# A change to a kernel

A Trainium2 kernel in raw Bass. Each change is traced through the code before it is run; then its result is given, and at the end why.

## The inputs

From the reference program:

~~~python
kernel_name = 'mk_decoder_preln_d1_seqx_r4_a7e439'
~~~

The reference program's inputs, by name, type and shape:

~~~text
x: float32 [4, 512, 512]
itok_BxS_13_99985: int32 [4, 512]
ctx_2048: float32 [4, 512, 512]
L0_attn_Wqk: float32 [512, 512]
L0_attn_bqk: float32 [512]
L0_attn_Wv: float32 [512, 512]
L0_attn_bv: float32 [512]
L0_attn_Wu: float32 [512, 512]
L0_attn_bu: float32 [512]
L0_attn_Wo: float32 [512, 512]
L0_attn_bo: float32 [512]
L0_attn_ln_g: float32 [512]
L0_attn_ln_b: float32 [512]
L0_ffn_W_up: float32 [2048, 512]
L0_ffn_W_gate: float32 [2048, 512]
L0_ffn_W_down: float32 [512, 2048]
~~~

## The kernel

This version passes the check below. Parts that the changes do not touch are left out, as marked.

~~~python
from contextlib import ExitStack
import numpy as np
import concourse.bass as bass
from concourse import mybir
ALU = mybir.AluOpType
ACT = mybir.ActivationFunctionType
AX = mybir.AxisListType
F32 = mybir.dt.float32
F16 = mybir.dt.float16
BF16 = mybir.dt.bfloat16
I32 = mybir.dt.int32
P = 128
B, S, D = 4, 512, 512
FF = 2048
K = D // P
T = S // P
NT = B * T
# ... lines 18 to 20 left out
STEPS = NT + E - 1
C = FF // P
# ... lines 23 to 26 left out
PARTS = ((0, 0), (1, 0), (0, 1))
READ = (0, 1, 2, 3, 5, 6, 7)
def decoder(nc, x, itok, ctx_w, Wqk, bqk, Wv, bv, Wu, bu, Wo, bo, ln_g, ln_b, W_up, W_gate, W_down, out):
# ... lines 30 to 37 left out
    att_v = [w.rearrange("(k p) n -> p k n", p=P) for w in (Wqk, Wv, Wu, Wo)]
# ... lines 39 to 43 left out
    x1_dram = nc.dram_tensor("sorted_residual", (NT * P, D + 3), F32, kind="Internal").ap()
    x1_v = x1_dram.rearrange("(c p) d -> p c d", p=P)
    rows = sb("rows", [P, NT, D + 3])
    w_att = sb("w_att", [P, 4, 2, K, D], F16)
# ... lines 48 to 50 left out
    nrm = sb("nrm", [P, T, D])
# ... lines 52 to 72 left out
    tok = sb("tok", [P, NT], I32)
    tokf = sb("tokf", [P, NT])
    last = sb("last", [P, E])
    base = sb("base", [P, E])
    pos_f = sb("pos_f", [P, NT])
    pos = sb("pos", [P, NT], I32)
# ... lines 79 to 88 left out
    xT = late[:, 0].bitcast(F16).rearrange("p (i k s) -> p i k s", i=2, k=K)
    a32 = late[:, 1, 0:2 * D].rearrange("p (i d) -> p i d", i=2)
    kvm = late[:, 1, 2 * D:3 * D].rearrange("p (k e) -> p k e", k=K)
    head_mask = late[:, 1, 3 * D:4 * D].rearrange("p (k e) -> p k e", k=K)
    rt = region[:, 5, 0, 0:(3 * E + 1 + E) * NT].rearrange("p (e c) -> p e c", c=NT)
    ge, member, before = rt[:, 0:E + 1], rt[:, E + 1:2 * E + 1], rt[:, 2 * E + 1:3 * E + 1]
    scan = region[:, 5, 1, 0:2 * E * NT].rearrange("p (i e c) -> p i e c", i=2, e=E)
    qT, kk, vv, uT, on = [region[:, i] for i in range(5)]
# ... lines 97 to 100 left out
    sorted_T = w_att[:].rearrange("p a b c d -> p (a b c d)")
    x3T = w_att
    att_slot = [stage[:, 0], stage[:, 1], on, n2[:, :, :]]
    out_slot = [w_moe[:, 0].rearrange("p a b c -> p (a b c)").bitcast(F32).rearrange("p (t d) -> p t d", t=T)[:, t] for t in range(T)]
    unit_slot = [stage[:, 0], stage[:, 1], nrm[:, :, :]]
    xs_slot = [n2[:, i] for i in range(3)]
    sv = w_moe[:, E - 1, 0, 0].bitcast(F32)[:, 0:9 * STEPS].rearrange("p (i j) -> p i j", j=STEPS)
    x_half = n2[:].rearrange("p t d -> p (t d)").bitcast(F16).rearrange("p (h n) -> p h n", h=2)
    x_turned = xT.rearrange("p i k (t s) -> p i (k t) s", s=P)
    half_out = x_half.rearrange("p h (k t s) -> p h t k s", k=K, t=T)
    nrm_blocks = nrm[:].rearrange("p t (k s) -> p t k s", s=P)
# ... lines 112 to 114 left out
    H = S // 2
    x3_flat = nrm[:].rearrange("p a d -> p (a d)")
    x3_part = x3_flat.rearrange("p (n s) -> p n s", s=H)
    x3h = stage[:, 1].rearrange("p a d -> p (a d)").bitcast(F16)[:, 0:2 * 7 * H].rearrange("p (h n) -> p h n", h=2)
    x3S = [w_att[:, 2 * i:2 * i + 2].rearrange("p a b c d -> p (a b c d)")[:, 0:2 * 7 * 2 * H] for i in range(2)]
# ... lines 120 to 122 left out
    sums_stage = stage[:, 0].rearrange("p a d -> p (a d)").bitcast(BF16).rearrange("p (j c n) -> p j c n", j=2, c=C // 2)
    top, bottom = slice(0, C // 2), slice(C // 2, C)
    A11, A12, A21, A22 = [[tern[j][:, c, k] for j in range(2)] for c in (top, bottom) for k in (slice(0, D // 2), slice(D // 2, D))]
    S1, S2, S3, S4 = [sums_late[:, 0, j] for j in range(2)], [sums_late[:, 1, j] for j in range(2)], A21, [sums_stage[:, j] for j in range(2)]
    u11, u21, u12, u22 = [n2[:, i] for i in range(4)]
    g11, g21, g12, g22 = tmp[:, 0], tmp[:, 1], tmpA[:, 0], tmpA[:, 1]
# ... lines 129 to 134 stand in the diff
        att_in3 stage_in0 stage_in1 scattered xs_in0 xs_in1 xs_in2 unit_in0 unit_in1 unit_in2
        out_done0 out_done1 out_done2 out_done3
# ... lines 137 to 143 stand in the diff
        x3_stat x3_aggr x3_norm x3_sum x3_hi x3_lo x3_hi_in x3_lo_in up_sums gate_sums
        up_mm up_copy up_add up_act gate_mm gate_copy gate_add hid_mul hid_hi hid_lo down_mm out_made""".split()
    s = {n: sem(n) for n in names}
    def wait_apart(eng, name, value):
        if not isinstance(value, int):
            eng.lower_val(value)
        eng.wait_ge(s["started"], 1)
        eng.wait_ge(s[name], value)
    block = es.enter_context(nc.Block())
    @block.sync
    def _(sp):
# ... lines 155 to 164 stand in the diff
        sp.dma_start(resid[:, T:NT], x_v[:, T:NT]).then_inc(s["x_rest"], 16)
        def expert_weights(b):
            sp.dma_start(stage[:, 0], ctx_v[:, bass.ds(b, 1)].rearrange("p a r d -> p (a r) d")).then_inc(
                s["stage_in0"], 16)
# ... lines 169 to 174 stand in the diff
                expert_weights(b)
                sp.wait_ge(s["w_lo"], 2)
                summed_unit(b, 0, 1)
            else:
                sp.wait_ge(s["abs_done"], 3 * b - 1)
                expert_weights(b)
                sp.wait_ge(s["abs_done"], 3 * b)
# ... lines 182 to 198 stand in the diff
                s[f"unit_in{j}"], 16)
        def sorted_tile(i):
            sp.dma_start(rows[:, i], x1_v[:, i]).then_inc(s[f"xs_in{i % 3}"], 16)
        sp.wait_ge(s["abs_done"], 3 * B - 1)
        unit(0, 0)
        sp.wait_ge(s["abs_done"], 3 * B)
# ... lines 205 to 221 stand in the diff
            for h in range(2):
                sp.wait_ge(s["x3_lo" if h else "x3_hi"], 2 * b + p + 1)
                sp.dma_start_transpose(out=x3S_in[b % 2][:, h, :, p * P:(p + 1) * P], in_=x3h[:, h]).then_inc(
                    s["x3_lo_in" if h else "x3_hi_in"], 16)
        sp.wait_ge(s["z_mm"], 11)
        for b in range(B):
            if b == 1:
                sp.wait_ge(s["z_mm"], STEPS)
            elif b > 1:
                sp.wait_ge(s["gate_mm"], 7 * T * (b - 1))
            for p in range(2):
                x3_turned(b, p)
        for t in range(T):
            sp.wait_ge(s[f"out_done{t}"], 16 * B)
    @block.gpsimd
    def _(pool):
# ... lines 238 to 245 left out
        def late_constants():
            pool.memset(head_mask[:, :, :], 1.0).then_inc(s["pool_const"], 1)
            pool.wait_ge(s["pool_const"], 4)
            hm = head_mask[:].rearrange("p k (j e) -> p k j e", e=HD)
# ... lines 250 to 257 left out
            pool.iota(row_id.rearrange("p n o -> p (n o)"), pattern=[[P, NT]], base=0, channel_multiplier=1).then_inc(s["starts_made"], 1)
        def rsqrt(i, aggr, wait, tiles, done, k):
            wait_apart(pool, aggr, wait)
            pool.tensor_scalar(ve[i][:, tiles], mv[i][:, tiles, 1], LN_EPS, 0.0, ALU.add, ALU.add).then_inc(s[done], 1)
            pool.wait_ge(s[done], 2 * k + 1)
            pool.tensor_tensor(rs[i][:, tiles], ve[i][:, tiles], halfs[:, tiles], ALU.pow).then_inc(s[done], 1)
        def rsqrt_tile(i, aggr, n0, t, done):
            rsqrt(i, aggr, n0 + t + 1, slice(t, t + 1), done, t)
# ... lines 266 to 277 left out
        def batch(b):
            pool.wait_ge(s["x_norm"], T * b + T)
# ... lines 280 to 282 left out
            if b < B - 1:
                rsqrt(0, "x_aggr", T * b + 2 * T, slice(0, T), "rs1", b)
# ... lines 285 to 289 left out
            if b < B - 1:
                rsqrt(1, "o_aggr", T * b + T, slice(0, T), "rs_o", b)
# ... lines 292 to 298 left out
        def step_tables():
# ... lines 300 to 305 left out
            for e in range(1, E):
                made_by(pool.tensor_scalar(last[:, e:e + 1], base[:, e:e + 1], float(NT * P - 1), float(P * e - P + 1),
                                           ALU.min, ALU.add))
            def count_of(dst, src, bounds):
                for n, bound in enumerate(bounds):
                    made_by(pool.tensor_scalar(part[n], src, bound, 0.0, ALU.is_ge, ALU.add))
                made_by(pool.tensor_tensor(dst, part[0], part[1], ALU.add))
                made_by(pool.tensor_tensor(dst, dst, part[2], ALU.add))
            count_of(expert, at, [last[:, e:e + 1] for e in range(1, E)])
            made_by(pool.tensor_scalar(tile, expert, -float(P), 0.0, ALU.mult, ALU.add))
# ... lines 316 to 318 left out
            made_by(pool.tensor_tensor(own[:, :], of_row, expert, ALU.subtract))
            made_by(pool.tensor_scalar(own[:, :], own[:, :], 0.0, CTX_SCALE ** -2, ALU.is_equal, ALU.mult))
            count_of(t4, tile, [float(S * m) for m in range(1, B)])
            made_by(pool.tensor_scalar(t4, t4, float(2 * K * S - S), 0.0, ALU.mult, ALU.add))
            made_by(pool.tensor_tensor(t4, t4, tile, ALU.add))
            made_by(pool.tensor_scalar(row, tile, 1.0 / P, 0.0, ALU.mult, ALU.add))
# ... lines 325 to 327 left out
        for t in range(T):
            rsqrt_tile(0, "x_aggr", 0, t, "rs1_first")
# ... lines 330 to 342 left out
        def third_rsqrt(k):
            rsqrt(0, "x3_aggr", 2 * k + 2, slice(2 * (k % 2), 2 * (k % 2) + 2), "rs3", k)
        def x3_lo(k):
# ... lines 346 to 348 left out
            pool.tensor_tensor(x3h[:, 1], x3_flat[:, 0:7 * H], x3h[:, 0], ALU.subtract).then_inc(s["x3_lo"], 1)
# ... lines 350 to 354 left out
        def hid_lo(n, q, u, g):
            pool.wait_ge(s["hid_hi"], 4 * n + q + 1)
            pool.tensor_tensor(hid[:, u, 1].rearrange("p q s -> p (q s)"), g, hid[:, u, 0].rearrange("p q s -> p (q s)"),
                               ALU.subtract).then_inc(s["hid_lo"], 1)
# ... lines 359 to 363 left out
        def group(b, t):
            n = T * b + t
            if n < NT - 1:
# ... lines 367 to 370 left out
            if n < NT - 1:
# ... lines 372 to 377 left out
        for b in range(B):
            for t in range(T):
                group(b, t)
        send_out(B - 1)
    @block.scalar
    def _(act):
# ... lines 384 to 390 stand in the diff
            if first:
                act.wait_ge(s["w_lo"], 4)
            else:
                act.wait_ge(s["half_hi_in"], 16 * (b1 - 1))
            act.activation(half_out[:, 0], nrm_blocks, ACT.Copy).then_inc(s["half_hi"], 1)
        def split(m):
            act.wait_ge(s[f"att_in{m}"], 16)
            act.activation(w_att[:, m, 0], att_slot[m], ACT.Copy).then_inc(s["w_hi"], 1)
# ... lines 399 to 402 left out
        def affine(b, k):
# ... lines 404 to 406 left out
            act.activation(tmpA[:, k % 2], tr[k % 2][:, :], ACT.Identity, bias=cols[:, 3, k:k + 1],
# ... lines 408 to 411 left out
        def v_act(b, t):
            act.wait_ge(s["v_bias"], T * b + t + 1)
            act.activation(vv[:, t], vv[:, t], ACT.Silu).then_inc(s["v_act"], 1)
# ... lines 415 to 419 left out
        def batch(b, first, last):
            for m in range(K):
                act.wait_ge(s["q_mm"], K * b + m + 1)
                if not first or m >= 2:
                    act.wait_ge(s["q_elu"], K * b + m - 1)
                act.activation(tmp[:, m % 2], acc[m % 2][:, :], ACT.Exp, bias=cols[:, 0, m:m + 1]).then_inc(s["q_exp"], 1)
            if first:
                split(2)
                for t in range(T):
                    v_act(b, t)
            else:
# ... lines 431 to 437 left out
                gated_hi(b - 1, 1)
                v_act(b, 0)
                affine(b - 1, 3)
                gated_hi(b - 1, 2)
                v_act(b, 1)
                gated_hi(b - 1, 3)
# ... lines 444 to 450 stand in the diff
                if not first and t == 1:
                    ctx_hi(b, 2)
            if first:
                ctx_hi(b, 0)
            if last:
                return
            magnitudes(b, 0)
            act.wait_ge(s["a_mul"], K * b)
            for m in range(K):
                u_act(b, m)
                if first and m < 3:
                    ctx_hi(b, m + 1)
                elif not first and m == 0:
                    ctx_hi(b, 3)
                if m == (2 if first else 0):
                    half_hi(b + 1, first)
                if first and m == 0:
                    split(3)
                elif not first and m == 2:
# ... lines 470 to 474 left out
        def u_act(b, m):
            act.wait_ge(s["u_mm"], K * b + m + 1)
            act.activation(uT[:, m], acc[m % 2][:, :], ACT.Silu, bias=cols[:, 1, m:m + 1]).then_inc(s["u_act"], 1)
# ... lines 478 to 481 left out
                act.activation(on[:, t], o_ps[t % 2][:, :], ACT.Copy).then_inc(s["o_copy"], 1)
        def unit_copies(g, j):
            for r in range(T):
                act.wait_ge(s["unit_mm"], T * (3 * g + j) + r + 1)
                if j < 2:
                    dst, src = tern[j][:, bass.ds(T * g + r, 1)].rearrange("p a n -> p (a n)"), q_ps[r][:, :]
# ... lines 488 to 496 stand in the diff
        with act.Fori(1, B - 1) as b:
            batch(b, False, False)
        batch(B - 1, False, True)
        ctx_hi(B - 1, 3)
        magnitudes(B - 1, 0)
        act.wait_ge(s["a_mul"], K * (B - 1))
        o_copies(B - 1)
        magnitudes(B - 1, 1)
        u_act(B - 1, 0)
        magnitudes(B - 1, 2)
        u_act(B - 1, 1)
        u_act(B - 1, 2)
# ... lines 509 to 512 left out
        u_act(B - 1, 3)
# ... lines 514 to 517 left out
        unit_copies(0, 0)
        unit_copies(0, 1)
        def xs_hi(i):
            act.wait_ge(s["tx_mm"], i + 1)
# ... lines 522 to 524 left out
            act.wait_ge(s["x3_sum"], 4 * k + 4)
            if k > 0:
                act.wait_ge(s["x3_hi_in"], 16 * k)
            act.activation(x3h[:, 0], x3_flat[:, 0:7 * H], ACT.Copy).then_inc(s["x3_hi"], 1)
        def expert_step(i):
            act.wait_ge(s["z_mm"], i + 1)
            act.wait_ge(s["h_mul"], i)
# ... lines 532 to 539 stand in the diff
            if i in (12, 15):
                x3_hi((i - 12) // 3)
        xs_hi(0)
        unit_copies(0, 2)
        for i in range(STEPS):
            expert_step(i)
        def silu(n, q, dst, src):
            act.activation(dst, src, ACT.Silu, scale=qs[:, 0:1]).then_inc(s["up_act"], 1)
# ... lines 548 to 578 left out
        hid_hi(NT - 1, 3, 2, g12)
    @block.vector
    def _(dve):
# ... lines 582 to 586 left out
        def normalise(i, dst, src, t, done):
            dve.tensor_scalar(dst, src, mv[i][:, t, 0:1], rs[i][:, t:t + 1], ALU.subtract, ALU.mult).then_inc(s[done], 1)
        def x_tile(n):
            return resid[:, bass.ds(n, 1)].rearrange("p a d -> p (a d)")
        def first_stats(b1, tiles=range(T)):
            for t in tiles:
                tile_stats(0, t, x_tile(T * b1 + t), "x_stat")
            if tiles[-1] == T - 1:
                for t in range(T):
                    aggregate(0, t, "x_stat", T * b1 + T, "x_aggr")
        def first_norm(b1, first):
            dve.wait_ge(s["rs1"], 2 * b1)
            if first:
                dve.wait_ge(s["t1_mm"], T)
            else:
                dve.wait_ge(s["half_lo"], b1 - 1)
            for t in range(T):
                normalise(0, nrm[:, t], x_tile(T * b1 + t), t, "x_norm")
        def half_lo(b1, first):
            dve.wait_ge(s["half_hi"], b1)
            if not first:
# ... lines 608 to 619 stand in the diff
        step = [0]
        def route(ins):
            step[0] += 1
            ins.then_inc(s["route_step"], 1)
            dve.wait_ge(s["route_step"], step[0])
        def routing_members():
            dve.wait_ge(s["tok_in"], 16)
# ... lines 627 to 633 left out
            route(dve.tensor_tensor(member[:, :, :], ge[:, 0:E], ge[:, 1:E + 1], ALU.subtract))
        def routing_starts():
            dve.wait_ge(s["route_mm"], 2)
            route(dve.tensor_copy(scan[:, 0], kv_ps[:, 0:E * NT].rearrange("p (e c) -> p e c", e=E)))
            dve.tensor_tensor(before[:, :, :], kv_ps[:, E * NT:2 * E * NT].rearrange("p (e c) -> p e c", e=E),
                              scan[:, 0], ALU.subtract).then_inc(s["route_read"], 1)
            dve.wait_ge(s["route_read"], 1)
            a, d = 0, 1
            while d < NT:
                dve.tensor_copy(scan[:, 1 - a, :, 0:d], scan[:, a, :, 0:d]).then_inc(s["route_step"], 1)
                step[0] += 1
                route(dve.tensor_tensor(scan[:, 1 - a, :, d:NT], scan[:, a, :, d:NT], scan[:, a, :, 0:NT - d], ALU.add))
                a, d = 1 - a, 2 * d
            count = scan[:, a, :, NT - 1]
# ... lines 648 to 650 left out
            assert d == NT and a == 0
        def routing_positions():
# ... lines 653 to 658 left out
            route(dve.tensor_tensor(before[:, :, :], ge[:, 0:E], member[:, :, :], ALU.mult))
            route(dve.tensor_reduce(pos_f[:, :], before[:, :, :].rearrange("p e c -> p c e"), AX.X, ALU.add))
            dve.tensor_copy(pos[:, :], pos_f[:, :]).then_inc(s["route_pos"], 1)
        def first_tile(t):
            wait_apart(dve, f"x_first{t}", 16)
            tile_stats(0, t, x_tile(t), "x_stat")
            aggregate(0, t, "x_stat", t + 1, "x_aggr")
        def first_tile_norm(t):
            dve.wait_ge(s["rs1_first"], 2 * t + 2)
            normalise(0, nrm[:, t], x_tile(t), t, "x_norm")
        first_tile(0)
# ... lines 670 to 680 stand in the diff
            if k == 0:
                dve.wait_ge(s["route_pos"], 1)
            if last:
                dve.wait_ge(s["u_act"], K * b + k + 1)
            elif k == 0:
                dve.wait_ge(s["u_act"], K * b + K)
# ... lines 687 to 689 left out
            dve.tensor_tensor(a32[:, k % 2], tmpA[:, k % 2], uT[:, k], ALU.mult).then_inc(s["a_mul"], 1)
        def gated_lo(b, k):
            dve.wait_ge(s["a_hi"], K * b + k + 1)
            dve.tensor_tensor(aT[:, 1, k], a32[:, k % 2], aT[:, 0, k], ALU.subtract).then_inc(s["a_lo"], 1)
        def v_bias(b, t):
            dve.wait_ge(s["v_mm"], T * b + t + 1)
            dve.tensor_tensor(vv[:, t], acc[t % 2][:, :], bv_bc[:, :], ALU.add).then_inc(s["v_bias"], 1)
# ... lines 697 to 706 left out
        def residual(b, t):
            dve.wait_ge(s["wo_mm"], T * b + t + 1)
            dve.wait_ge(s["bias_added"], T * b + t + 1)
            dve.tensor_tensor(x_tile(T * b + t), acc[t % 2][:, :], x_tile(T * b + t), ALU.add).then_inc(s["x1_done"], 1)
# ... lines 711 to 721 left out
        def ctx_lo(b, k):
# ... lines 723 to 725 left out
            dve.scalar_tensor_tensor(out=lo, in0=prep[:, :], scalar=CTX_SCALE, in1=hi, op0=ALU.mult,
                                     op1=ALU.subtract).then_inc(s["ctx_lo"], 1)
        def q_elu(b, m):
            dve.wait_ge(s["q_exp"], K * b + m + 1)
            dve.tensor_scalar(tmp[:, m % 2], tmp[:, m % 2], 1.0, -1.0, ALU.min, ALU.add).then_inc(s["q_clip"], 1)
            dve.wait_ge(s["q_clip"], K * b + m + 1)
# ... lines 732 to 750 stand in the diff
                for t in range(T):
                    v_bias(b, t)
                routing_starts()
                ctx_lo(b, 0)
                dve.wait_ge(s["x_rest"], 16)
            else:
# ... lines 757 to 775 left out
                if not last:
                    first_norm(b + 1, False)
# ... lines 778 to 781 left out
            if first:
                first_stats(b + 1)
                ctx_lo(b, 1)
                split(3)
                ctx_lo(b, 2)
                first_norm(b + 1, True)
            ctx_lo(b, 3)
            if not last:
                half_lo(b + 1, first)
# ... lines 791 to 805 left out
        def two_signs(j, second):
            if second:
                dve.tensor_scalar(signs[:, j % 2, 1], unit_slot[j], thr[:, 1, j:j + 1], -1.0, ALU.is_lt,
                                  ALU.mult).then_inc(s["sign_b"], 1)
                return
            dve.wait_ge(s[f"unit_in{j}"], 16)
            if j < 2:
                dve.wait_ge(s["o_mm" if j else "u_mm"], NT)
# ... lines 814 to 816 left out
        def negative(i):
            q, g, j = i + 3, 1 + i // 3, i % 3
            dve.wait_ge(s[f"unit_in{j}"], 16 * (g + 1))
            dve.wait_ge(s["unit_mm"], T * (q - 1))
            dve.tensor_scalar(signs[:, q % 2, 0], unit_slot[j], thr[:, 1, j:j + 1], None, ALU.is_lt).then_inc(s["sign_a"], 1)
        def signed(i):
            q, j = i + 3, i % 3
            dve.wait_ge(s["sign_a"], q + 1)
            dve.scalar_tensor_tensor(out=signs[:, q % 2, 1], in0=unit_slot[j], scalar=thr[:, 0, j:j + 1],
                                     in1=signs[:, q % 2, 0], op0=ALU.is_gt, op1=ALU.subtract).then_inc(s["sign_b"], 1)
# ... lines 827 to 845 left out
        dve.tensor_scalar(qs[:, :], prep[:, 0:3], 1.0 / (FF * D), Q_EPS, ALU.mult, ALU.add).then_inc(s["scale_step"], 1)
        dve.wait_ge(s["scale_step"], 2)
        dve.tensor_scalar(thr[:, 0], qs[:, :], 0.5, None, ALU.mult).then_inc(s["scale_step"], 1)
        dve.tensor_scalar(thr[:, 1], qs[:, :], -0.5, None, ALU.mult).then_inc(s["scale_step"], 1)
        dve.tensor_tensor(hk[:, 1:2], qs[:, 0:1], qs[:, 1:2], ALU.mult).then_inc(s["scale_step"], 1)
        dve.wait_ge(s["scale_step"], 5)
        dve.tensor_scalar(hk[:, 1:2], hk[:, 1:2], qs[:, 2:3], HID_SCALE, ALU.mult, ALU.mult).then_inc(s["scale_step"], 1)
        dve.reciprocal(hk[:, 0:1], qs[:, 0:1]).then_inc(s["scale_step"], 1)
        dve.wait_ge(s["scale_step"], 7)
        dve.tensor_scalar(hk[:, 0:1], hk[:, 0:1], 1.0 / HID_SCALE, None, ALU.mult).then_inc(s["scale_step"], 1)
# ... lines 856 to 867 left out
        def xs_norm(i):
            dve.wait_ge(s[f"xs_in{i % 3}"], 16 * (i // 3 + 1))
            if i >= 3:
                dve.wait_ge(s["tx_mm"], i - 2)
            dve.tensor_scalar(xs_slot[i % 3], x_tile(i), row_mean[:, i], row_root[:, i], ALU.subtract, ALU.mult).then_inc(
                s["xs_norm"], 1)
        def xs_lo(i):
            dve.wait_ge(s["xs_hi"], i + 1)
            hi, lo = (x3T[:, i // T, h, :, (i % T) * P:(i % T + 1) * P] for h in range(2))
            dve.tensor_tensor(lo, tx_ps.rearrange("p (k s) -> p k s", k=K), hi, ALU.subtract).then_inc(s["xs_lo"], 1)
        def y_add(i):
            tile = dve.value_load(step_tile[0:1, i:i + 1], min_val=0, max_val=NT - 1)
            dve.wait_ge(s["y_mm"], i + 1)
            dve.wait_ge(s["y_evac"], i)
            dve.scalar_tensor_tensor(out=x_tile(tile), in0=y_ps[:, :], scalar=own[:, i:i + 1], in1=x_tile(tile),
                                     op0=ALU.mult, op1=ALU.add).then_inc(s["y_evac"], 1)
# ... lines 884 to 889 left out
        def x3_normalise(k):
# ... lines 891 to 895 left out
            normalise(0, nrm[:, 0], left, 2 * p, "x3_norm")
            normalise(0, x3_part[:, 7], right[:, 0:H], 2 * p + 1, "x3_norm")
            normalise(0, x3_part[:, 2], right[:, H:S], 2 * p + 1, "x3_norm")
        def x3_sums(k):
            def less(dst, a, b):
                dve.tensor_tensor(x3_part[:, dst], x3_part[:, a], x3_part[:, b], ALU.subtract).then_inc(s["x3_sum"], 1)
# ... lines 902 to 907 left out
            less(6, 1, 5)
        def weight_sum(j, n):
            done = "gate_sums" if j else "up_sums"
            dst, a, b, op = ((S1, A21, A22, ALU.add), (S3, A11, A21, ALU.subtract), (S2, S1, A11, ALU.subtract),
                             (S4, A12, S2, ALU.subtract))[n]
            if n > 0:
# ... lines 914 to 921 stand in the diff
            if i + 1 < NT:
                xs_lo(i + 1)
            if i + 2 < NT:
                xs_norm(i + 2)
            if i > 0:
                y_add(i - 1)
            if i in (11, 14):
# ... lines 929 to 936 stand in the diff
                dve.wait_ge(s["y_evac"], i)
                x3_stats(i - 9)
            if i == 11:
                dve.wait_ge(s["unit_copy"], 12 * T)
                weight_sum(0, 0)
                weight_sum(1, 0)
# ... lines 943 to 947 left out
                weight_sum(1, 2)
            if i == 16:
                x3_stats(2)
            if i == 17:
                weight_sum(0, 3)
                weight_sum(1, 3)
# ... lines 954 to 960 stand in the diff
            for t, part in zip(tiles, parts):
                dve.wait_ge(s["down_mm"], part)
                if b > 0:
                    dve.wait_ge(s[f"out_done{t}"], 16 * b)
                dve.scalar_tensor_tensor(out=out_slot[t], in0=ffy_ps[t][:, :], scalar=hk[:, 1:2],
                                         in1=x_tile(T * b + t), op0=ALU.mult, op1=ALU.add).then_inc(s["out_made"], 1)
        def gated(n, q, u, g):
            dve.wait_ge(s["up_act"], 4 * n + q + 1)
            dve.scalar_tensor_tensor(out=g, in0=u, scalar=hk[:, 0:1], in1=g, op0=ALU.mult, op1=ALU.mult).then_inc(
                s["hid_mul"], 1)
        def hid_lo(n, q, u, g):
            dve.wait_ge(s["hid_hi"], 4 * n + q + 1)
            dve.tensor_tensor(hid[:, u, 1].rearrange("p q s -> p (q s)"), g, hid[:, u, 0].rearrange("p q s -> p (q s)"),
                              ALU.subtract).then_inc(s["hid_lo"], 1)
        def group(b, t):
            n = T * b + t
            ends = n == NT - 1
# ... lines 978 to 1042 left out
        finish(B - 1, range(T), [4 * NT - 3 + i for i in range(T)])
    @block.tensor
    def _(pe):
        def transposes(dst, src):
            for i in range(4):
                mm = pe.transpose(dst[:, i * P:(i + 1) * P], src(i), ident[:, :])
            return mm
        def partial(dst, lhs, rhs, pairs, chunks, start, stop):
            steps = [(i, j, k) for k in chunks for i, j in pairs]
            for n, step in enumerate(steps):
                mm = pe.matmul(dst, lhs(*step), rhs(*step), start=(start and n == 0), stop=(stop and n == len(steps) - 1))
            return mm
        ones_b = ones[:, :].bitcast(BF16)
        def keep_busy(bank, n):
            for i in range(n):
                pe.matmul(bank[:, 0:P], ones_b[:, 0:P], ones_b[:, P:2 * P], start=True, stop=True)
        def product(dst, lhs, rhs):
            return partial(dst, lhs, rhs, PARTS, range(K), True, True)
# ... lines 1061 to 1069 stand in the diff
        def head_norm(b, last, chunks):
            pe.wait_ge(s["o_norm"], T * b + T)
            for k in chunks:
                if k < 2:
                    pe.wait_ge(s["k_copy"], T * b + 3 + k)
                else:
                    pe.wait_ge(s["n_aff"], K * b + k - 1)
                transposes(tr[k % 2], lambda t: on[:, t, k * P:(k + 1) * P]).then_inc(s["tn_mm"], 1)
        def project(b, bank_free):
            pe.wait_ge(s["w_lo"], 4)
            if bank_free is not None:
                pe.wait_ge(s["a_lo"], K * b + K)
            for t in range(T):
                if t < 2:
                    if bank_free is not None:
                        pe.wait_ge(s["v_bias"], bank_free + t)
                    else:
                        pe.wait_ge(s["u_act"], K * b + 3 + t)
                else:
                    pe.wait_ge(s["x1_done"], T * b + t - 1)
                cut = slice(t * P, (t + 1) * P)
                dst = acc[t % 2][:, :]
                lhs, rhs = lambda i, j, k: aT[:, i, k, cut], lambda i, j, k: w_att[:, 3, j, k]
                if bank_free is None and t == 0:
                    for k in range(K):
                        pe.wait_ge(s["a_lo"], K * b + k + 1)
                        mm = partial(dst, lhs, rhs, PARTS, [k], k == 0, k == K - 1)
                    mm.then_inc(s["wo_mm"], 1)
                else:
                    product(dst, lhs, rhs).then_inc(s["wo_mm"], 1)
        def u_part(b, m, first):
            if m < 2:
                if first:
                    pe.wait_ge(s["v_bias"], 3 + m)
                else:
                    pe.wait_ge(s["x1_done"], T * (b - 1) + 3 + m)
            else:
                pe.wait_ge(s["u_act"], K * b + m - 1)
# ... lines 1108 to 1138 stand in the diff
            if first:
                routing_sums()
            else:
                head_norm(b - 1, False, (0, 1))
            pe.wait_ge(s["w_lo"], 2)
            for t in range(T):
                if t < 2:
# ... lines 1146 to 1148 left out
                cut = slice(t * P, (t + 1) * P)
                product(acc[t % 2][:, :], lambda i, j, k: xT[:, i, k, cut],
                        lambda i, j, k: w_att[:, 1, j, k]).then_inc(s["v_mm"], 1)
# ... lines 1152 to 1156 left out
            for t in range(T):
                if t < 2:
                    if first:
                        pe.wait_ge(s["x_lo"], 3 + t)
# ... lines 1161 to 1164 left out
                transposes(tr[t % 2], lambda k: qT[:, k, t * P:(t + 1) * P]).then_inc(s["tk_mm"], 1)
# ... lines 1166 to 1170 left out
            pe.wait_ge(s["w_lo"], 3)
            if last:
                ctx_part(b, 3)
            else:
                for m in range(K):
                    u_part(b, m, first)
                    if first and m < 3:
                        ctx_part(b, m + 1)
                    elif not first and m == 0:
# ... lines 1180 to 1194 stand in the diff
                        pe.wait_ge(s["o_copy"], T * (b - 1) + 3 + t)
# ... lines 1196 to 1201 stand in the diff
        def routing_sums():
            pe.wait_ge(s["route_step"], E + 3)
            pe.wait_ge(s["pool_const"], 3)
            flat = member[:, :, :].rearrange("p e c -> p (e c)")
            n = E * NT
            pe.matmul(kv_ps[:, 0:n], ones[:, :], flat, start=True, stop=True).then_inc(s["route_mm"], 1)
            pe.matmul(kv_ps[:, n:2 * n], tri[:, :], flat, start=True, stop=True).then_inc(s["route_mm"], 1)
        def unit_transposes(g, j):
            u = 3 * g + j
            pe.wait_ge(s["sign_b"], u + 1)
            for r in range(T):
                if u > 0:
                    pe.wait_ge(s["unit_copy"], T * (u - 1) + r + 1)
                for q in range(T):
                    cut = slice(q * P, (q + 1) * P)
                    for h in range(2) if u < 3 else (1,):
                        mm = pe.matmul(q_ps[r][:, cut], signs[:, u % 2, h, r, cut], ident_b[:, :],
                                       start=(h == 0 or u >= 3), stop=(h == 1))
                mm.then_inc(s["unit_mm"], 1)
        pe.wait_ge(s["pool_const"], 1)
        keep_busy(kv_ps, 46)
        pe.wait_ge(s["ident_made"], 1)
        first_norm()
        keep_busy(kv_ps, 16)
# ... lines 1226 to 1240 left out
        pe.wait_ge(s["o_copy"], NT)
        unit_transposes(0, 0)
        keep_busy(ps[3], 84)
        unit_transposes(0, 1)
        keep_busy(ps[3], 16)
        def xs_transpose(i):
            pe.wait_ge(s["xs_norm"], i + 1)
            pe.wait_ge(s["xs_lo"], i)
            transposes(tx_ps, lambda k: xs_slot[i % 3][:, k * P:(k + 1) * P]).then_inc(s["tx_mm"], 1)
# ... lines 1250 to 1255 left out
        def first(i, e, off):
            w = weights_of(e)
            pe.wait_ge(s["xs_lo"], min(i, NT - 1) + 1)
            pe.wait_ge(s["h_mul"], i)
            product(z_ps[:, :], lambda i, j, k: sorted_T[:, bass.ds(off + (i * K + k) * S, P)], w).then_inc(s["z_mm"], 1)
        def second(i, e):
# ... lines 1262 to 1264 left out
            product(y_ps[:, :], lambda i, j, k: hT[:, i, k * P:(k + 1) * P], w).then_inc(s["y_mm"], 1)
        def expert_step(i, experts, off):
            first(i, experts[i], off)
            if i + 1 < NT:
                xs_transpose(i + 1)
            if i + 1 < STEPS:
                experts.append(expert_of(i + 1))
# ... lines 1272 to 1279 stand in the diff
            return off
        pe.wait_ge(s["route_ready"], 3)
        experts, off = [expert_of(0)], offset_of(0)
        xs_transpose(0)
        unit_transposes(0, 2)
        for i in range(STEPS):
            off = expert_step(i, experts, off)
        def part(bank, w, c, slot, m):
            for q in range(2):
                for h in range(2):
                    for k in range(2):
                        mm = pe.matmul(wk_ps[bank][:, q * H:(q + 1) * H], w[:, c + q, k * P:(k + 1) * P],
                                       x3S_part[slot][:, h, m, k], start=(h == 0 and k == 0), stop=(h == 1 and k == 1))
            return mm
        def down(c, u, tiles, begins, ends):
            for t in tiles:
                for q in range(2):
                    for h in range(2):
                        mm = pe.matmul(ffy_ps[t][:, :], hid[:, u, h, q, (t % 2) * P:(t % 2 + 1) * P], tern[2][:, c + q],
                                       start=(begins and q == 0 and h == 0), stop=(ends and q == 1 and h == 1))
            return mm
        def downs(n, i):
            t, b = n % T, n // T
            u, c, tiles, lo = ((0, 2 * t, (0, 1), 1), (1, C // 2 + 2 * t, (0, 1), 3),
# ... lines 1304 to 1310 left out
            down(c, u, tiles, t == 0 and i % 2 == 0, t == T - 1 and i % 2 == 1).then_inc(s["down_mm"], 1)
        def group(b, t):
            n, slot, c = T * b + t, b % 2, 2 * t
            def up(m, w, x):
                if m == 4:
                    pe.wait_ge(s["up_copy"], n + 1)
                elif m > 4:
                    pe.wait_ge(s["up_add"], 7 * n + READ[m - 4])
                elif n > 0:
                    pe.wait_ge(s["gate_add"], 7 * n - 7 + READ[m + 3])
                part((14 * n + m) % 4, w[0], c, slot, x).then_inc(s["up_mm"], 1)
            def gate(m, w, x):
                if m == 4:
                    pe.wait_ge(s["gate_copy"], n + 1)
                elif m > 4:
# ... lines 1326 to 1347 left out
            if n < NT - 1:
# ... lines 1349 to 1352 left out
            if n == NT - 1:
# ... lines 1354 to 1363 left out
        for t, (first, then) in enumerate((((0, 1), (1, 3)), ((0, 1), (1, 3)), ((3, 3), (2, 4)), ((3, 3), (2, 4)))):
            for u, lo in (first, then):
                pe.wait_ge(s["hid_lo"], 4 * NT - 4 + lo)
                mm = down(c + C // 2 if u in (1, 3) else c, u, (t,), False, u == then[0])
            mm.then_inc(s["down_mm"], 1)
# ... lines 1369 to 1385 left out
~~~

## The check

Each version is built for the chip and then run in the instruction-level simulator with its race detector on. The run must end, and the outputs must be finite and agree with the reference within bounds. A version can fail by a data race, a semaphore race, a deadlock, NaN or inf, wrong values, a read of memory that it has not written, or a refusal by the build. The simulator fills memory that was never written with NaN and refuses most reads of bytes that still belong to an earlier tile.

## Change 1, to the kernel above

~~~diff
--- before.py
+++ after.py
@@ -129,6 +129,8 @@
     hid = w_moe[:, 1].rearrange("p a b c -> p (a b c)").rearrange("p (u h q s) -> p u h q s", u=4, h=2, q=2)
     ps = [es.enter_context(nc.psum_tensor(f"bank{i}", [P, 512], F32)) for i in range(8)]
     acc, tr, kv_ps, o_ps, prep = ps[0:2], ps[2:4], ps[4], ps[5:7], ps[7]
+    first_bank = [ps[2], ps[3], ps[5], ps[6]]
+    kv_half = [kv_ps, ps[2]]
     z_ps, y_ps, tx_ps, th_ps, q_ps = ps[0], ps[1], ps[2], ps[3], ps[4:8]
     ffy_ps, wk_ps = ps[0:4], ps[4:8]
     names = """x_first0 x_first1 x_first2 x_first3 x_rest cols_in rows_in tok_in att_in0 att_in1 att_in2
@@ -137,7 +139,7 @@
         ident_made pool_const started scatter_out starts_made bias_added rs1_first rs1 rs_o rs_o_last rs2 rs2_last rs3
         w_hi w_lo ctx_mm ctx_hi ctx_lo abs_done abs_mm scale_step
         route_step route_pos steps_made route_mm route_read route_ready
-        x_stat x_aggr x_norm t1_mm x_hi x_lo half_hi half_lo half_hi_in half_lo_in
+        x_stat x_aggr x_norm t1_mm x_hi x_hi3 x_lo half_hi half_lo half_hi_in half_lo_in
         q_mm q_exp q_clip q_elu tn_mm n_aff a_mul a_hi a_lo v_mm v_bias v_act wo_mm x1_done
         x2_stat x2_aggr var_eps xs_norm tk_mm k_copy u_mm u_act kv_mm kv_evac o_mm o_copy o_stat o_aggr o_norm
         tx_mm xs_hi xs_lo z_mm z_act h_mul th_mm h_hi h_lo y_mm y_evac sign_a sign_b unit_mm unit_copy
@@ -155,10 +157,14 @@
         for t in range(T):
             sp.dma_start(resid[:, t], x_v[:, t]).then_inc(s[f"x_first{t}"], 16)
         sp.dma_start(att_slot[0], att_v[0]).then_inc(s["att_in0"], 16)
-        for i, v in enumerate((bqk, bu, ln_g, ln_b)):
+        def column_in(i, v):
             sp.dma_start(cols[:, i], column(v), allow_slow_non_contiguous=True).then_inc(s["cols_in"], 16)
+        column_in(0, bqk)
+        sp.dma_start(att_slot[1], att_v[1]).then_inc(s["att_in1"], 16)
         sp.dma_start(tok[:, :], tok_v, allow_slow_non_contiguous=True).then_inc(s["tok_in"], 16)
-        for m in (1, 2, 3):
+        for i, v in ((1, bu), (2, ln_g), (3, ln_b)):
+            column_in(i, v)
+        for m in (2, 3):
             sp.dma_start(att_slot[m], att_v[m]).then_inc(s[f"att_in{m}"], 16)
         sp.dma_start(bv_bc[:, :], bv.partition_broadcast(P)).then_inc(s["rows_in"], 16)
         sp.dma_start(bo_bc[:, :], bo.partition_broadcast(P)).then_inc(s["rows_in"], 16)
@@ -169,6 +175,12 @@
         def summed_unit(b, j, slot):
             sp.dma_start(stage[:, slot], unit_v[j][:, bass.ds(b, 1)].rearrange("p a r d -> p (a r) d")).then_inc(
                 s[f"stage_in{slot}"], 16)
+        def batch_turned(b):
+            sp.wait_ge(s["u_mm"], K * b)
+            sp.wait_ge(s["half_hi"], b)
+            sp.dma_start_transpose(out=x_turned[:, 0], in_=x_half[:, 0]).then_inc(s["half_hi_in"], 16)
+            sp.wait_ge(s["half_lo"], b)
+            sp.dma_start_transpose(out=x_turned[:, 1], in_=x_half[:, 1]).then_inc(s["half_lo_in"], 16)
         def weights(b, first):
             if first:
                 sp.wait_ge(s["w_lo"], 1)
@@ -182,17 +194,14 @@
                 summed_unit(b, 0, 1)
             sp.wait_ge(s["ctx_mm"], 4 * b + 4)
             summed_unit(b, 1, 0)
+            if first:
+                batch_turned(1)
             sp.wait_ge(s["abs_done"], 3 * b + 1)
             summed_unit(b, 2, 1)
-        def batch_turned(b):
-            sp.wait_ge(s["u_mm"], K * b)
-            sp.wait_ge(s["half_hi"], b)
-            sp.dma_start_transpose(out=x_turned[:, 0], in_=x_half[:, 0]).then_inc(s["half_hi_in"], 16)
-            sp.wait_ge(s["half_lo"], b)
-            sp.dma_start_transpose(out=x_turned[:, 1], in_=x_half[:, 1]).then_inc(s["half_lo_in"], 16)
         weights(0, True)
         for b in range(1, B):
-            batch_turned(b)
+            if b > 1:
+                batch_turned(b)
             weights(b, False)
         def unit(g, j):
             sp.dma_start(unit_slot[j], unit_v[j][:, bass.ds(g, 1)].rearrange("p a r d -> p (a r) d")).then_inc(
@@ -205,17 +214,15 @@
         unit(0, 1)
         sp.wait_ge(s["half_lo"], B - 1)
         unit(0, 2)
-        sp.wait_ge(s["sign_b"], 1)
-        unit(1, 0)
         sp.wait_ge(s["scattered"], 16 * NT)
         for i in range(3):
             sorted_tile(i)
-        for n in range(1, 9):
+        for n in range(9):
             sp.wait_ge(s["sign_b"], n + 1)
             unit(1 + n // 3, n % 3)
-            sp.wait_ge(s["tx_mm"], n)
-            sorted_tile(n + 2)
-        for i in range(11, NT):
+            sp.wait_ge(s["tx_mm"], n + 1)
+            sorted_tile(n + 3)
+        for i in range(12, NT):
             sp.wait_ge(s["tx_mm"], i - 2)
             sorted_tile(i)
         def x3_turned(b, p):
@@ -384,7 +391,7 @@
         def first_norm(b1, tiles=range(T)):
             for t in tiles:
                 act.wait_ge(s["t1_mm"], T * b1 + t + 1)
-                act.activation(xT[:, 0, :, t * P:(t + 1) * P], tr[t % 2].rearrange("p (k s) -> p k s", k=K),
+                act.activation(xT[:, 0, :, t * P:(t + 1) * P], first_bank[t].rearrange("p (k s) -> p k s", k=K),
                                ACT.Copy).then_inc(s["x_hi"], 1)
         def half_hi(b1, first):
             act.wait_ge(s["x_norm"], T * b1 + T)
@@ -444,7 +451,7 @@
                 v_act(b, 2)
                 v_act(b, 3)
                 ctx_hi(b, 1)
-            act.wait_ge(s["kv_mm"], b)
+            act.wait_ge(s["kv_mm"], 2 * b)
             for t in range(T):
                 act.wait_ge(s["tk_mm"], T * b + t + 1)
                 act.activation(kk[:, t], tr[t % 2][:, :], ACT.Copy).then_inc(s["k_copy"], 1)
@@ -488,9 +495,8 @@
                 else:
                     dst, src = tern[j][:, T * r:T * r + T, bass.ds(P * g, P)], q_ps[r].rearrange("p (c d) -> p c d", c=T)
                 act.activation(dst, src, ACT.Copy).then_inc(s["unit_copy"], 1)
-        first_norm(0, (0, 1))
+        first_norm(0, (0, 1, 2))
         split(0)
-        first_norm(0, (2, 3))
         split(1)
         act.wait_ge(s["cols_in"], 64)
         batch(0, True, False)
@@ -532,8 +538,8 @@
             act.activation(sil, z_ps[:, :], ACT.Silu, scale=1.0 / CTX_SCALE).then_inc(s["z_act"], 1)
             if i + 1 < NT:
                 xs_hi(i + 1)
-            if i < 9:
-                unit_copies(1 + i // 3, i % 3)
+            if 0 < i < 10:
+                unit_copies(1 + (i - 1) // 3, (i - 1) % 3)
             act.wait_ge(s["th_mm"], i + 1)
             act.wait_ge(s["y_mm"], i)
             act.activation(hT[:, 0], th_ps[:, :], ACT.Copy).then_inc(s["h_hi"], 1)
@@ -608,12 +614,18 @@
                 dve.wait_ge(s["half_lo_in"], 16 * (b1 - 1))
             dve.tensor_tensor(half_out[:, 1], nrm_blocks, half_out[:, 0], ALU.subtract).then_inc(
                 s["half_lo"], 1)
-        def first_norm_lo(b1, tiles):
-            for t in tiles:
-                dve.wait_ge(s["x_hi"], T * b1 + t + 1)
-                cut = slice(t * P, (t + 1) * P)
-                dve.tensor_tensor(xT[:, 1, :, cut], tr[t % 2].rearrange("p (k s) -> p k s", k=K),
-                                  xT[:, 0, :, cut], ALU.subtract).then_inc(s["x_lo"], 1)
+        def first_hi(t):
+            dve.wait_ge(s["t1_mm"], t + 1)
+            dve.tensor_copy(xT[:, 0, :, t * P:(t + 1) * P], first_bank[t].rearrange("p (k s) -> p k s", k=K)).then_inc(
+                s["x_hi3"], 1)
+        def first_lo(t):
+            if t == T - 1:
+                dve.wait_ge(s["x_hi3"], 1)
+            else:
+                dve.wait_ge(s["x_hi"], t + 1)
+            cut = slice(t * P, (t + 1) * P)
+            dve.tensor_tensor(xT[:, 1, :, cut], first_bank[t].rearrange("p (k s) -> p k s", k=K), xT[:, 0, :, cut],
+                              ALU.subtract).then_inc(s["x_lo"], 1)
         def split(m):
             dve.wait_ge(s["w_hi"], m + 1)
             dve.tensor_tensor(w_att[:, m, 1], att_slot[m], w_att[:, m, 0], ALU.subtract).then_inc(s["w_lo"], 1)
@@ -670,11 +682,13 @@
         for t in range(1, T):
             first_tile(t)
             first_tile_norm(t - 1)
-        first_norm_lo(0, (0, 1))
+        first_lo(0)
         first_tile_norm(T - 1)
+        first_lo(1)
+        first_hi(T - 1)
+        first_lo(2)
+        first_lo(3)
         split(0)
-        first_norm_lo(0, (2, 3))
-        split(1)
         routing_members()
         dve.wait_ge(s["cols_in"], 64)
         def gated_mul(b, k, last=False):
@@ -732,19 +746,23 @@
             dve.scalar_tensor_tensor(out=qT[:, m], in0=acc[m % 2][:, :], scalar=cols[:, 0, m:m + 1],
                                      in1=tmp[:, m % 2], op0=ALU.add, op1=ALU.max).then_inc(s["q_elu"], 1)
         def kv_mask(b):
-            dve.wait_ge(s["kv_mm"], b + 1)
             dve.wait_ge(s["pool_const"], 7)
-            dve.tensor_tensor(kvm[:].rearrange("p k e -> p (k e)"), kv_ps[:, :],
-                              head_mask[:].rearrange("p k e -> p (k e)"), ALU.mult).then_inc(s["kv_evac"], 1)
+            for h in range(2):
+                dve.wait_ge(s["kv_mm"], 2 * b + h + 1)
+                cut = slice(2 * h, 2 * h + 2)
+                dve.tensor_tensor(kvm[:, cut], kv_half[h].rearrange("p (k e) -> p k e", k=K)[:, cut], head_mask[:, cut],
+                                  ALU.mult).then_inc(s["kv_evac"], 1)
         def batch(b, first, last):
             dve.wait_ge(s["o_mm"], T * b)
             q_elu(b, 0)
             q_elu(b, 1)
-            if not first:
+            if first:
+                split(1)
+            else:
                 head_norm(b - 1)
             q_elu(b, 2)
             q_elu(b, 3)
-            dve.wait_ge(s["kv_mm"], b)
+            dve.wait_ge(s["kv_mm"], 2 * b)
             if first:
                 split(2)
                 dve.wait_ge(s["rows_in"], 32)
@@ -914,8 +932,8 @@
                 dve.wait_ge(s[done], n)
             dve.tensor_tensor(dst[j], a[j], b[j], op).then_inc(s[done], 1)
         def expert_step(i):
-            if i < 9:
-                signed(i)
+            if 0 < i < 10:
+                signed(i - 1)
             dve.wait_ge(s["z_act"], i + 1)
             dve.wait_ge(s["h_hi"], i)
             dve.tensor_tensor(h32, z_ps[:, :], sil, ALU.mult).then_inc(s["h_mul"], 1)
@@ -929,8 +947,8 @@
                 x3_normalise((i - 11) // 3)
             if i in (12, 15):
                 x3_sums((i - 12) // 3)
-            if i + 1 < 9:
-                negative(i + 1)
+            if i < 9:
+                negative(i)
             dve.wait_ge(s["h_hi"], i + 1)
             dve.tensor_tensor(hT[:, 1], th_ps[:, :], hT[:, 0], ALU.subtract).then_inc(s["h_lo"], 1)
             if i in (9, 10):
@@ -954,7 +972,6 @@
         xs_norm(0)
         xs_lo(0)
         xs_norm(1)
-        negative(0)
         for i in range(STEPS):
             expert_step(i)
         def finish(b, tiles, parts):
@@ -1061,9 +1078,7 @@
         def first_norm():
             for t in range(T):
                 pe.wait_ge(s["x_norm"], t + 1)
-                if t >= 2:
-                    pe.wait_ge(s["x_lo"], t - 1)
-                transposes(tr[t % 2], lambda k: nrm[:, t, k * P:(k + 1) * P]).then_inc(s["t1_mm"], 1)
+                transposes(first_bank[t], lambda k: nrm[:, t, k * P:(k + 1) * P]).then_inc(s["t1_mm"], 1)
         def ctx_part(b, k):
             pe.wait_ge(s["ctx_lo"], 4 * b + k)
             transposes(prep, lambda r: stage[:, 0, r, k * P:(k + 1) * P]).then_inc(s["ctx_mm"], 1)
@@ -1108,31 +1123,33 @@
             product(acc[m % 2][:, :], lambda i, j, k: w_att[:, 2, j, k, m * P:(m + 1) * P],
                     lambda i, j, k: xT[:, i, k]).then_inc(s["u_mm"], 1)
         def batch(b, first, last):
-            for m in range(K):
+            def query(m):
+                return (acc[m % 2][:, :], lambda i, j, k: w_att[:, 0, j, k, m * P:(m + 1) * P], lambda i, j, k: xT[:, i, k])
+            if first:
+                pe.wait_ge(s["w_hi"], 1)
+                pe.wait_ge(s["x_hi"], T - 1)
+                pe.wait_ge(s["x_hi3"], 1)
+                for m in range(2):
+                    partial(*query(m), [(0, 0)], range(K), True, False)
+                pe.wait_ge(s["x_lo"], T)
+                for m in range(2):
+                    partial(*query(m), [(1, 0)], range(K), False, False)
+                pe.wait_ge(s["w_lo"], 1)
+                for m in range(2):
+                    partial(*query(m), [(0, 1)], range(K), False, True).then_inc(s["q_mm"], 1)
+                keep_busy(kv_ps, 18)
+            for m in range(2 if first else 0, K):
                 if m < 2:
-                    if not first:
-                        pe.wait_ge(s["u_act"], K * (b - 1) + 3 + m)
+                    pe.wait_ge(s["u_act"], K * (b - 1) + 3 + m)
                 else:
                     pe.wait_ge(s["q_elu"], K * b + m - 1)
-                dst = acc[m % 2][:, :]
-                lhs, rhs = lambda i, j, k: w_att[:, 0, j, k, m * P:(m + 1) * P], lambda i, j, k: xT[:, i, k]
-                if first and m == 0:
-                    pe.wait_ge(s["w_hi"], 1)
-                    pe.wait_ge(s["x_hi"], T)
-                    partial(dst, lhs, rhs, [(0, 0)], range(K), True, False)
-                    pe.wait_ge(s["w_lo"], 1)
-                    partial(dst, lhs, rhs, [(0, 1)], range(K), False, False)
-                    pe.wait_ge(s["x_lo"], T)
-                    partial(dst, lhs, rhs, [(1, 0)], range(K), False, True).then_inc(s["q_mm"], 1)
-                elif m == 0:
+                if m == 0:
                     pe.wait_ge(s["half_hi_in"], 16 * b)
-                    partial(dst, lhs, rhs, [(0, 0), (0, 1)], range(K), True, False)
+                    partial(*query(m), [(0, 0), (0, 1)], range(K), True, False)
                     pe.wait_ge(s["half_lo_in"], 16 * b)
-                    partial(dst, lhs, rhs, [(1, 0)], range(K), False, True).then_inc(s["q_mm"], 1)
+                    partial(*query(m), [(1, 0)], range(K), False, True).then_inc(s["q_mm"], 1)
                 else:
-                    product(dst, lhs, rhs).then_inc(s["q_mm"], 1)
-                if first and m == 1:
-                    keep_busy(kv_ps, 44)
+                    product(*query(m)).then_inc(s["q_mm"], 1)
                 if not first and m == 1:
                     pe.wait_ge(s["stage_in0"], 32 * b + 16)
                     ctx_part(b, 0)
@@ -1180,15 +1197,16 @@
                         ctx_part(b, 3)
             pe.wait_ge(s["k_copy"], T * b + T)
             pe.wait_ge(s["v_act"], T * b + T)
-            pe.wait_ge(s["kv_evac"], b)
+            pe.wait_ge(s["kv_evac"], 2 * b)
             if first:
                 pe.wait_ge(s["route_read"], 1)
             for m in range(K):
                 cut = slice(m * P, (m + 1) * P)
                 for t in range(T):
-                    mm = pe.matmul(kv_ps[:, cut], kk[:, t, cut], vv[:, t, cut], start=(t == 0), stop=(t == T - 1))
-            mm.then_inc(s["kv_mm"], 1)
-            pe.wait_ge(s["kv_evac"], b + 1)
+                    mm = pe.matmul(kv_half[m // 2][:, cut], kk[:, t, cut], vv[:, t, cut], start=(t == 0), stop=(t == T - 1))
+                if m % 2 == 1:
+                    mm.then_inc(s["kv_mm"], 1)
+            pe.wait_ge(s["kv_evac"], 2 * b + 1)
             for t in range(T):
                 if t < 2:
                     if not first:
@@ -1196,6 +1214,8 @@
                 else:
                     pe.wait_ge(s["o_copy"], T * b + t - 1)
                 for k in range(K):
+                    if t == 0 and k == 2:
+                        pe.wait_ge(s["kv_evac"], 2 * b + 2)
                     cut = slice(k * P, (k + 1) * P)
                     mm = pe.matmul(o_ps[t % 2][:, cut], qT[:, k, t * P:(t + 1) * P], kvm[:, k], start=True, stop=True)
                 mm.then_inc(s["o_mm"], 1)
@@ -1272,8 +1292,8 @@
                 off = offset_of(i + 1)
             if i > 0:
                 second(i - 1, experts[i - 1])
-            if i < 9:
-                unit_transposes(1 + i // 3, i % 3)
+            if 0 < i < 10:
+                unit_transposes(1 + (i - 1) // 3, (i - 1) % 3)
             pe.wait_ge(s["h_mul"], i + 1)
             pe.wait_ge(s["h_lo"], i)
             transposes(th_ps, lambda k: h32[:, k * P:(k + 1) * P]).then_inc(s["th_mm"], 1)
~~~

### Trace

1. The hunks, in order.
- New names: `first_bank` = banks 2, 3, 5, 6; `kv_half` = bank 4 and bank 2 (also `tr[0]`); semaphore `x_hi3`.
- SP loads: `bqk`, `att_in1`, `tok`, the other three columns, `att_in2`, `att_in3`.
- SP `batch_turned(1)` moves inside `weights(0, True)`.
- SP unit loop: `unit(1, 0)` moves into the loop; `sorted_tile(n + 3)` behind `tx_mm >= n + 1`; tail from 12.
- ACT: `first_norm` reads `first_bank[t]`, tiles 0 to 2; `kv_mm` wait doubled; `unit_copies` one step later.
- DVE: `first_hi`, `first_lo`; `split(1)` into batch 0; `kv_mask` in two halves; `signed`, `negative` one step later.
- PE: `first_norm` loses its `x_lo` wait; batch 0 queries interleaved over banks 0 and 1; kv matmuls split over banks 4 and 2; `kv_mm`, `kv_evac` count 2 per batch; `unit_transposes` one step later.

2. Load order. `cols_in` still gets 4 × 16, and ACT and DVE both wait for 64, the full count. `att_slot[1]` is `stage[:, 1]`, read behind `att_in1`. No partial count is waited on.

3. First norm. PE writes banks 2, 3, 5, 6 once each, so the removed `x_lo` wait had only guarded reuse of `tr`. Bank t < 3: ACT reads behind `t1_mm >= t + 1`, DVE `first_lo(t)` behind `x_hi >= t + 1`, so the two readers never overlap. The Trainium skill page "PSUM — Partial Sum Buffer" counts read against read on one bank as a collision, which this order avoids. Bank 6: only DVE reads; `first_hi(3)` waits `t1_mm >= 4`, `first_lo(3)` waits `x_hi3 >= 1` before reading the fp16 half. `first_hi` is a PSUM fp32 to SBUF fp16 copy, legal on VectorE. `x_hi` now ends at 3 and PE waits `T - 1` = 3. `x_lo` ends at 4. Later writes to banks 2, 3, 5, 6 follow `pe.wait_ge(s["x_lo"], T)` in PE's stream. Closed.

4. Start-up cycle? DVE `first_lo(0)` needs `x_hi` 1, from `t1_mm` 1, from `x_norm` 1, issued earlier on DVE. `first_tile_norm(3)` precedes `first_hi(3)`. ACT's third copy needs `x_norm` 3, made before `first_lo(0)`. ACT `split(0)` needs only `att_in0`. No loop.

5. Batch 0 queries. m = 0 and 1 use different banks, each with `start` on its first matmul only and `stop` on the last of pair (0, 1). Pair (1, 0) reads `w_att[:, 0, 0]` and `xT[:, 1]` behind `x_lo >= 4`; pair (0, 1) reads `w_att[:, 0, 1]` behind `w_lo >= 1`. `q_mm` reaches 2, then m = 2, 3 wait `q_elu` 1, 2. All three pairs are summed as before. `keep_busy(kv_ps, 18)` writes bank 4 ahead of `routing_sums` in PE order, at the old place.

6. `split(1)` on DVE. It needs `w_hi >= 2`, which ACT makes before its batch. `w_lo` order stays 0, 1, 2, 3. PE needs `w_lo >= 2` only before the v products, after `q_mm` 4; DVE's `q_elu(0, 0)` and `q_elu(0, 1)` need `q_mm` 1, 2 only. SP's `w_lo >= 2` before overwriting `stage[:, 1]` still means split 1 is done.

7. Bank 2 as `kv_half[1]`. Who last read it before the kv matmuls m = 2, 3 (columns 256 to 511)? ACT's k copies: `k_copy >= T*b + T` is waited. The earlier head-norm reads by `affine` precede `tk` writes to the same bank, which are unchanged and earlier on PE. After the write, DVE reads behind `kv_mm >= 2b + 2`. Who writes bank 2 next? `head_norm` transposes or the next `tk`, both later on PE than `pe.wait_ge(s["kv_evac"], 2 * b + 2)` at t = 0, k = 2. For b = 0 that is 2, for b = 3 it is 8, the totals. Half 0: DVE reads bank 4 behind `kv_mm >= 2b + 1` while PE writes bank 2, a different bank. The views are [P, 2, 128] on all three operands, and only written columns are read: k = 0, 1 of bank 4, k = 2, 3 of bank 2. Each group m starts after the previous one ended, so clearing bits harms nothing. `kvm` rewrite in batch b follows `kv_mm`, and DVE waits `o_mm >= T*b` at batch start. The doubled waits `2*b` on ACT and DVE equal the old point, all kv matmuls of batch b − 1. The o matmuls at k = 0, 1 need only `kv_evac >= 2b + 1`. Any other wait on `kv_mm` or `kv_evac` would lie in omitted lines.

8. `batch_turned(1)` earlier. It now blocks SP before `summed_unit(0, 2, 1)`, which increments `stage_in1` to 32. Do `u_mm >= 4`, `half_hi >= 1`, `half_lo >= 1` depend on that load? PE `u_part(0, 3)` follows `ctx_part(0, 3)`, already waited as `ctx_mm >= 4`; it needs `u_act` 2. ACT `half_hi(1)` sits in the u loop at m = 2, after `magnitudes(0, 0)` only, and needs `w_lo >= 4`, `x_norm >= 8`. DVE makes these in `split(3)` and `first_norm(1, True)`, then `ctx_lo(0, 3)` and `half_lo(1)`. None names `stage_in1` at 32. The body of `magnitudes` and lines 470 to 474 are left out; by SP's waits `abs_done` 1 frees slot 1, so the reader of the third load is a later call. Data guards of the transposes (`u_mm`, `half_hi`, `half_lo`) move with them, and both stay on SP's one transposing stream.

9. Shifted unit chain. Unit u = i + 3. DVE `negative(i)` now in step i, waits `unit_in{j} >= 16(g + 1)` and `unit_mm >= 4(q − 1)`: i = 0 needs 8 (units 0, 1, before the loop); i = 1 needs 12 (unit 2, before the loop); i = 2 needs 16, unit 3, PE step 1, which needs `sign_b >= 4` from `signed(0)` at the start of DVE step 1; i = 8 needs 40, unit 9, PE step 7. PE step i issues `unit_transposes` before its `h_mul >= i + 1` wait; it needs `signed(i − 1)`, first in DVE step i, and `unit_copy` of unit i + 1 from ACT step i − 1. ACT step i copies wait `unit_mm` from PE step i, which needs nothing later on ACT. The last copy is in step 9, reaching 48 before DVE's `12 * T` wait at i = 11. Arguments (g, j) cover the same nine units.

10. SP loop. n = 0: `sign_b` 1, `unit(1, 0)`, `tx_mm` 1, tile 3. `negative(0)` in DVE step 0 needs that unit; `scattered` and `sign_b` 1 come earlier. `xs_norm(3)` in step 1 needs tile 3, available. n = 3: `sign_b >= 4` from the start of DVE step 1, then `unit(2, 0)` for `negative(3)`, `tx_mm` 4 (PE step 2, needs `xs_norm(3)`), tile 6 for step 4. n = 8: `sign_b` 9 from step 6, unit for `negative(8)`, `tx_mm` 9 from PE step 7, tile 11 for step 9. Tile i waits `tx_mm >= i − 2`, which implies `xs_norm(i − 3)` passed its `xs_in` wait, so each `xs_in` has one DMA in flight. `unit_in{j}` likewise: `sign_b >= n + 1` follows the slot's last reader. With `nrm` as slot 2, its last reader `signed(8)` is in step 9, before `x3_normalise` at 11; `stage` slots end earlier.

11. Weighing. No fault surfaced in the printed lines. The riskiest new access is the kv write and DVE read of bank 2, closed by `k_copy >= T*b + T` before and `pe.wait_ge(s["kv_evac"], 2 * b + 2)` after. The remaining doubt is a cycle through `batch_turned(1)` in omitted lines. The version is expected to pass.

Verdict before the run: it passes the check (chance of passing: 80 in 100).

### Result

The version passed the check. It also gave the right result on a Trainium2 chip.

## Why change 1 passed

A near version failed with a data race:

~~~text
PsumBankConflict: PSUM bank conflict (core 0): DVE READ(bank4) and the earlier PE WRITE(bank4) both use PSUM bank 4, partitions 0-31, and nothing orders them: the earlier instruction is PE instruction #290 and engine DVE is only synchronized with PE instructions through #282.
Prior Instruction I-4344 :  PE Matmult out=[dt.float32@bank4_set+384:[[512, 128], [1, 128]]] in=[dt.float32@region_set+6016:[[12288, 128], [1, 128]], dt.float32@region_set+3968:[[12288, 128], [1, 128]]] start_tensor_calc=False stop_tensor_calc=True tile_size=(128, 128) tile_position=(0, 0)  update:S[kv_mm]++1
[cut]
~~~

From that version to this one:

~~~diff
--- before.py
+++ after.py
@@ -131,4 +131,5 @@
     acc, tr, kv_ps, o_ps, prep = ps[0:2], ps[2:4], ps[4], ps[5:7], ps[7]
     first_bank = [ps[2], ps[3], ps[5], ps[6]]
+    kv_half = [kv_ps, ps[2]]
     z_ps, y_ps, tx_ps, th_ps, q_ps = ps[0], ps[1], ps[2], ps[3], ps[4:8]
     ffy_ps, wk_ps = ps[0:4], ps[4:8]
@@ -750,5 +751,5 @@
                 dve.wait_ge(s["kv_mm"], 2 * b + h + 1)
                 cut = slice(2 * h, 2 * h + 2)
-                dve.tensor_tensor(kvm[:, cut], kv_ps.rearrange("p (k e) -> p k e", k=K)[:, cut], head_mask[:, cut],
+                dve.tensor_tensor(kvm[:, cut], kv_half[h].rearrange("p (k e) -> p k e", k=K)[:, cut], head_mask[:, cut],
                                   ALU.mult).then_inc(s["kv_evac"], 1)
         def batch(b, first, last):
@@ -1203,5 +1204,5 @@
                 cut = slice(m * P, (m + 1) * P)
                 for t in range(T):
-                    mm = pe.matmul(kv_ps[:, cut], kk[:, t, cut], vv[:, t, cut], start=(t == 0), stop=(t == T - 1))
+                    mm = pe.matmul(kv_half[m // 2][:, cut], kk[:, t, cut], vv[:, t, cut], start=(t == 0), stop=(t == T - 1))
                 if m % 2 == 1:
                     mm.then_inc(s["kv_mm"], 1)
~~~

The change makes `kv_mm` count twice per batch, so DVE's `kv_mask` starts on half 0 behind `kv_mm >= 2 * b + 1` while PE still writes groups m = 2, 3. The rule comes from the Trainium skill page "PSUM — Partial Sum Buffer": two engines on one bank and quadrant at once collide, even on disjoint columns.

The near version kept both halves in `kv_ps`. Its message names a DVE read of bank 4 and an unordered PE write, I-4344, at `bank4_set+384` with `update:S[kv_mm]++1`. That is the last matmul of m = 3 (3 × 128 = 384). DVE was synchronized only through PE instruction #282, eight instructions before #290. Groups m = 2, 3 hold 2 × 4 = 8 matmuls, so #282 is the last matmul of m = 1 and the read is the h = 0 `tensor_tensor`.

`kv_half = [kv_ps, ps[2]]` with `kv_half[m // 2][:, cut]` sends m = 2, 3 to bank 2, so bank 4 is quiet once `kv_mm` reaches `2 * b + 1`. Bank 2 is also `tr[0]`. `pe.wait_ge(s["k_copy"], T * b + T)` puts ACT's reads before the kv write, and `pe.wait_ge(s["kv_evac"], 2 * b + 2)` puts DVE's read before PE's next transposes there. This version was also right on the chip; no chip run of the near version is shown.

The trace in hindsight. Step 7 decided it: it placed the half 0 read on bank 4 while PE writes bank 2, the separation the near version lacked. One detail in step 9: for PE step 1 the copies of unit 2 come from `unit_copies(0, 2)` before ACT's loop, not from ACT step 0.

Step 7 rested on left-out lines for the order of `affine` reads before the `tk` writes and for other waits on `kv_mm` or `kv_evac`. Step 8 guessed the body of `magnitudes` from SP's waits. Step 10 took `scattered` and the first `sign_b` increments from unprinted code. The pass settles the doubt of step 11: the earlier `batch_turned(1)` closes no cycle, and no omitted wait on the doubled counters fails.

To carry over. When a PSUM result is split so that VectorE or ScalarE reads the first part while TensorE still writes the second, check that the parts lie in different banks (or quadrants), since disjoint columns of one bank still collide. Then check the waits before and after on the bank that was borrowed.
